# A change to a kernel

A Trainium2 kernel in raw Bass for eight cores. Each change is traced through the code before it is run; then its result is given, and at the end why.

## The inputs

The reference program's inputs, by name, type and shape, before any split over the cores:

~~~text
L0_attn_x: float32 [4, 2048, 2048]
L0_attn_Wkv_d: float32 [512, 2048]
L0_attn_bkv_d: float32 [512]
L0_attn_Wq_d: float32 [512, 2048]
L0_attn_bq_d: float32 [512]
L0_attn_Wk_u: float32 [1024, 512]
L0_attn_bk_u: float32 [1024]
L0_attn_Wq_u: float32 [1024, 512]
L0_attn_bq_u: float32 [1024]
L0_attn_Wv_u: float32 [2048, 512]
L0_attn_bv_u: float32 [2048]
L0_attn_Wrk: float32 [1024, 2048]
L0_attn_brk: float32 [1024]
L0_attn_Wrq: float32 [1024, 512]
L0_attn_brq: float32 [1024]
L0_attn_Wo: float32 [2048, 2048]
L0_attn_bo: float32 [2048]
L0_ffn_norm_w: float32 [2048]
L0_ffn_gate_w: float32 [16, 2048]
L0_ffn_gate_b: float32 [16]
L0_ffn_w1: float32 [16, 4096, 2048]
L0_ffn_b1: float32 [16, 4096]
L0_ffn_w2: float32 [16, 2048, 2048]
L0_ffn_b2: float32 [16, 2048]
~~~

## The kernel

This version passes the check below. Parts that the changes do not touch are left out, as marked.

~~~python
import contextlib
import math
import numpy as np
import concourse.bass as bass
import concourse.mybir as mybir
from concourse.bass_utils import run_bass_kernel_spmd
F32 = mybir.dt.float32
BF16 = mybir.dt.bfloat16
I32 = mybir.dt.int32
U32 = mybir.dt.uint32
AF = mybir.ActivationFunctionType
ALU = mybir.AluOpType
AX = mybir.AxisListType
B, S, E = 4, 2048, 2048
H, LAT, D, R = 16, 512, 128, 64
NEXP, II = 16, 2048
TOK = 1024
# ... lines 18 to 22 left out
CAP = TOK
NROW = NEXP * CAP
SKIP = 131072.0
NTILE = 32 + NEXP - 1
# ... lines 27 to 41 left out
KB = 1024
SEG_A = SBUF_BASE
SEG_B1 = SEG_A + 4 * KB
SEG_B2 = SEG_B1 + 64 * KB
SEG_C = SEG_B2 + 64 * KB
SEG_D = SEG_C + 16 * KB
SEG_E = SEG_D + 32 * KB
# ... lines 49 to 53 left out
def host_prep(inp):
    f32 = np.float32
    T = lambda a: np.ascontiguousarray(np.asarray(a, dtype=f32).T)
# ... lines 57 to 59 left out
    out["wku"] = _slab_pack(T(inp["L0_attn_Wk_u"]), 16, 64)
    out["wqu"] = _slab_pack(T(inp["L0_attn_Wq_u"]), 16, 64)
    out["wrk"] = _slab_pack(T(inp["L0_attn_Wrk"]), 16, 64)
# ... lines 63 to 69 stand in the diff
    out["bku"] = np.ascontiguousarray(np.tile(A("L0_attn_bk_u").reshape(16, 64).T, (2, 1)))
    out["bqu"] = np.ascontiguousarray(A("L0_attn_bq_u").reshape(16, 64).T)
    out["brk"] = np.ascontiguousarray(np.tile(A("L0_attn_brk").reshape(16, 64).T, (2, 1)))
    brq = np.zeros((128, 16), f32)
    brq[64:] = A("L0_attn_brq").reshape(16, 64).T
    out["brq"] = brq
    out["bvu"] = A("L0_attn_bv_u").reshape(1, 2048)
    out["bo"] = A("L0_attn_bo").reshape(1, 2048)
    out["normw"] = A("L0_ffn_norm_w").reshape(1, 2048)
    out["gateb"] = A("L0_ffn_gate_b").reshape(1, 16)
    out["gatew"] = _slab_pack(T(inp["L0_ffn_gate_w"]), 1, 16)
# ... lines 81 to 87 stand in the diff
        w1s[e] = w1p[e].T.reshape(16, 128, 2, 8, 256).transpose(3, 1, 0, 2, 4)
    out["w1s"] = w1s.reshape(16 * 8 * 128, 8192)
    out["b1r"] = np.ascontiguousarray(
        np.asarray(inp["L0_ffn_b1"], dtype=f32)[:, perm].reshape(16, 2, 8, 256).transpose(0, 2, 1, 3)
        .reshape(16, 4096))
# ... lines 93 to 102 left out
    rc = np.concatenate([NROW - CAP * np.arange(16), np.arange(16), tile, tile // 2, tile % 2,
                         128 * np.arange(8)]).astype(f32)
    p = np.arange(128)
    out["rc"] = np.concatenate([np.tile(rc, (128, 1)), p[:, None],
# ... lines 107 to 134 left out
    def up(self):
        self.n += 1
        return self.n
SEM_NAMES = (
# ... lines 139 to 141 left out
    "wh_ld0", "wh_ld1", "p3_ps", "p3_ev", "rp_ps", "rp_done", "qst1", "qst2",
    "wvu_ld", "bvu_ld", "qt_ld0", "qt_ld1", "v_ps", "v_ev", "sc_ps", "nms_rdy", "dd_rdy", "c1_rdy", "ex_rdy",
    "dg_rdy", "tr_ps", "tr_evd", "tr_eva", "pv_ps", "pv_ev", "at_st0", "at_st1",
    "wo_ld0", "wo_ld1", "wo_ld2", "wo_ld3", "bo_ld", "nw_ld", "attw_ld", "x1_ld0", "x1_ld1",
# ... lines 146 to 152 stand in the diff
    "y_ev", "ys_st0", "ys_st1", "ys_st2", "ys_st3", "ys_st4", "ys_st5", "ys_st6", "ys_st7",
    "yk_ld0", "yk_ld1", "acc_ld0", "acc_ld1", "x1r_ld0", "x1r_ld1", "cb_done",
# ... lines 155 to 157 left out
def build_program():
    nc = bass.Bass("TRN2", target_bir_lowering=False)
    gi = lambda name, shape: nc.dram_tensor(name, list(shape), F32, kind="ExternalInput").ap()
    d = {}
    d["xk"] = gi("xk", (SF, E))
    d["cosk"] = nc.dram_tensor("cosk", [128, SF], BF16, kind="ExternalInput").ap()
    d["sink"] = nc.dram_tensor("sink", [128, SF], BF16, kind="ExternalInput").ap()
    for n, shp in [
# ... lines 166 to 172 stand in the diff
                   ("gateb", (1, 16)), ("gatew", (1, 128, 16, 16)),
                   ("b1r", (16, 4096)), ("b2", (16, 2048)),
# ... lines 175 to 180 stand in the diff
    x1D = nc.dram_tensor("x1_scr", [TOK, E], F32, kind="Internal").ap()
    accD = nc.dram_tensor("acc_scr", [TOK, E], F32, kind="Internal").ap()
    tokD = nc.dram_tensor("tok_scr", [NROW + 128, E], BF16, kind="Internal").ap()
    yD = nc.dram_tensor("y_scr", [NTILE * 128, E], F32, kind="Internal").ap()
    attnD = nc.dram_tensor("attn_scr", [2, 128, 16, 512], BF16, kind="Internal").ap()
    qTD = nc.dram_tensor("qt_scr", [16, 128, TOK], BF16, kind="Internal").ap()
    qTDs = nc.dram_tensor("qts_scr", [16, 128, TOK], BF16, kind="Internal").ap()
    psum = nc.alloc_psum_tensor([128, 4096], F32)
    bank = lambda i: psum[:, i * 512:(i + 1) * 512]
    bank_bf = lambda i: psum[:, i * 512:(i + 1) * 512].bitcast(BF16)
    def sb(name, shape, dtype, offset):
        nbytes = int(np.prod(shape[1:])) * mybir.dt.size(dtype)
        assert SBUF_BASE <= offset and offset + nbytes <= SBUF_TOP, (name, offset, nbytes)
        return nc.alloc_sbuf_tensor_at(name, shape=shape, dtype=dtype, offset=offset)
    ident = sb("identb", [128, 128], BF16, SEG_A)
    ident32 = sb("ident32", [128, 128], F32, SEG_A + 256)
    gatew_sb = sb("gatew", [128, 16 * 16], F32, SEG_A + 1280)
    gateb_b = sb("gatebb", [128, 16], F32, SEG_A + 2304)
    stat = sb("stat", [128, 384], F32, SEG_A + 2432)
# ... lines 200 to 229 left out
    qThs = [sb(f"qThs{i}", [128, TOK], BF16, SEG_B1 + 4 * KB + i * 2 * KB) for i in range(2)]
    wvu_sb = sb("wvu", [128, 4 * 2048], BF16, SEG_B1 + 32 * KB)
    v4 = sb("v4", [128, 16 * 512], BF16, SEG_B1 + 48 * KB)
    probsT = [sb("probsT0", [128, 16 * 512], BF16, SEG_D),
              sb("probsT1", [128, 16 * 512], BF16, SEG_B1 + 8 * KB)]
    probs = [sb(f"probs{i}", [128, SF], BF16, SEG_D + 16 * KB + i * 4 * KB) for i in range(2)]
    bvu_b = sb("bvub", [128, 2048], F32, SEG_D + 24 * KB)
# ... lines 237 to 253 stand in the diff
    Mb = sb("Mb", [128, 128], BF16, SEG_R + 512)
    sidx = sb("sidx", [128, 32], I32, SEG_R + 768)
    gk = sb("gk", [128, 32], F32, SEG_R + 896)
    GT32 = stat[0:16, 256:384]
    lowb = sb("lowb", [128, 256], BF16, SEG_E + 26 * KB)
    cmpb = sb("cmpb", [128, 256], BF16, SEG_E + 26 * KB + 512)
    eqb = sb("eqb", [128, 256], BF16, SEG_E + 27 * KB)
    cnt = sb("cnt", [128, 16], F32, SEG_R + 1024)
# ... lines 262 to 283 stand in the diff
    actT = sb("actT", [128, MT * 2048], BF16, SEG_D)
    xr = [sb(f"xr{i}", [128, E], BF16, (SEG_E if i < 2 else SEG_D + 8 * KB) + i * 4 * KB) for i in range(4)]
    afs = [sb(f"afs{i}", [128, 256], F32, SEG_D + 24 * KB + i * KB) for i in range(2)]
    ufs = [sb(f"ufs{i}", [128, 256], F32, SEG_D + 26 * KB + i * KB) for i in range(2)]
    actb = [sb(f"actb{i}", [128, 256], BF16, SEG_D + 28 * KB + i * 512) for i in range(3)]
    yb_at = ([SEG_E + (18 + 2 * i) * KB for i in range(4)] +
             [SEG_C + 12 * KB, SEG_C + 14 * KB, SEG_D + 12 * KB, SEG_D + 14 * KB])
# ... lines 291 to 302 left out
    N_P3 = 96
    N_QT = 128
    def pe_program(e, sm):
# ... lines 306 to 343 left out
        def swapped(g):
            ro = 0 if g % 6 in (1, 3) else 64
            e.wait_ge(sm["p3_ev"], g + 1)
            if g >= 2:
                e.wait_ge(sm["rp_done"], g - 1)
# ... lines 349 to 353 left out
        for h in range(16):
            sl = h % 2
            e.wait_ge(sm[f"wh_ld{sl}"], 64 * (h // 2 + 1))
            for pair in range(2):
# ... lines 358 to 360 left out
                if g >= 3:
                    e.wait_ge(sm["p3_ev"], g - 2)
# ... lines 363 to 385 left out
            for tc in range(2):
                g = 6 * h + 4 + tc
                e.wait_ge(sm["p3_ev"], g - 3)
# ... lines 389 to 427 left out
        def weighted_values(k):
# ... lines 429 to 437 left out
            mm.then_inc(sm["pv_ps"], 1)
        e.wait_ge(sm["p3_ev"], N_P3)
        e.wait_ge(sm["rp_done"], N_P3)
# ... lines 441 to 460 left out
        def p5_rest(i):
            e.wait_ge(sm["t_rdy"], i + 1)
            if i > 0:
                e.wait_ge(sm["acc_rdy"], 4 * i)
            for g in range(4):
                tb = 4 + g % 2
                if g >= 2:
# ... lines 468 to 474 stand in the diff
                mm = e.matmul(bank(6)[:, 0:16], t32T[:, kc * 128:(kc + 1) * 128],
                              gatew_sb[:, kc * 16:(kc + 1) * 16], start=(kc == 0), stop=(kc == 15))
# ... lines 477 to 484 left out
            e.transpose(bank(4)[0:16, 0:128], gates[:, 16 * i:16 * i + 16], ident32[:, :]).then_inc(sm["gt_ps"], 1)
            e.wait_ge(sm["gt_ev"], i + 1)
            e.wait_ge(sm["sidx_rdy"], i + 1)
            for eo in range(4):
                e.matmul(bank(4 + eo), GT32, b2sb[0:16, eo * 512:(eo + 1) * 512],
                         start=True, stop=True).then_inc(sm["b2_ps"], 1)
        e.wait_ge(sm["pv_ev"], 32)
        e.wait_ge(sm["c_sp"], CSP_ALL)
        e.wait_ge(sm["c_pool"], 32)
# ... lines 494 to 507 stand in the diff
                p5_rest(i - 1)
        p5_rest(7)
        e.wait_ge(sm["acc_rdy"], 32)
# ... lines 511 to 513 left out
        mm.then_inc(sm["cnt_ps"], 1)
# ... lines 515 to 542 left out
        e.wait_ge(sm["b1_rdy"], 4)
# ... lines 544 to 588 left out
    def dve_program(e, sm):
        dv, seq = sm["dv"], Count()
        def stats(src):
            for bc in range(4):
                ins = e.bn_stats(out=stat[:, 2 + 6 * bc:8 + 6 * bc], in_=src[:, bc * 512:(bc + 1) * 512])
            ins.then_inc(dv, 1)
            e.wait_ge(dv, seq.up())
            return e.bn_aggr(out=stat[:, 0:2], in_=stat[:, 2:26])
        e.memset(epsb[:, :], EPS).then_inc(sm["c_eps"], 1)
        for kt in range(16):
            p = kt % 2
            e.wait_ge(sm[f"x_ld{p}"], 16 * (kt // 2 + 1))
            stats(xw[p]).then_inc(sm["bn_rdy"], 1)
# ... lines 602 to 604 left out
            e.tensor_scalar(out=xnb[p][:, :], in0=xw[p][:, :], scalar1=stat[:, 0:1],
                            scalar2=stat[:, 27 + 2 * p:28 + 2 * p],
                            op0=ALU.subtract, op1=ALU.mult).then_inc(sm["xn_rdy"], 1)
# ... lines 608 to 619 left out
        def rope_a(g):
# ... lines 621 to 624 left out
            if g >= 2:
                e.wait_ge(sm["rp_done"], g - 1)
            e.wait_ge(sm["p3_ev"], g + 1)
# ... lines 628 to 632 left out
        def rope_b(g, mul_done):
# ... lines 634 to 637 left out
            dst = (krs[g % 3][64:128, :] if r >= 4 else
                   kT[half, h * SF + r * 512: h * SF + (r + 1) * 512])
            e.tensor_add(dst, cosb[g % 2][half, :], rotb[g % 2][half, :]).then_inc(sm["rp_done"], 1)
# ... lines 641 to 676 left out
        def evacuate(n):
            k = n // 4
            if n % 4 == 0 and k >= 2:
                e.wait_ge(sm["pv_ps"], k - 1)
# ... lines 681 to 684 left out
        for hg in range(4):
            if hg > 0:
                e.wait_ge(sm["pv_ps"], 8 * hg)
            for kt in range(16):
                e.wait_ge(sm["v_ps"], hg * 16 + kt + 1)
                e.scalar_tensor_tensor(out=v4[:, kt * 512:(kt + 1) * 512], in0=bank(7), scalar=1.0,
                                       in1=bvu_b[:, hg * 512:(hg + 1) * 512],
                                       op0=ALU.mult, op1=ALU.add).then_inc(sm["v_ev"], 1)
            for j in range(32):
# ... lines 694 to 697 left out
                half_max(n, 1)
                if j > 0:
# ... lines 700 to 744 stand in the diff
            other = lg.unsqueeze(1).to_broadcast([128, 16, 16])
            own = lg.unsqueeze(2).to_broadcast([128, 16, 16])
# ... lines 747 to 750 left out
            e.tensor_mul(eqb[:, :], eqb[:, :], lowb[:, :]).then_inc(dv, 1)
            e.wait_ge(dv, seq.up())
            e.tensor_add(cmpb[:, :], cmpb[:, :], eqb[:, :]).then_inc(dv, 1)
# ... lines 754 to 764 stand in the diff
            e.reduce_sum(out=stat[:, 160:161], in_=eg, axis=AX.X).then_inc(dv, 1)
            e.wait_ge(dv, seq.up())
# ... lines 767 to 772 stand in the diff
            e.tensor_tensor(out=w, in0=rc[:, 0:16], in1=posw[:, 16 * i:16 * i + 16],
                            op=ALU.subtract).then_inc(dv, 1)
            e.wait_ge(dv, seq.up())
            e.tensor_mul(w, w, M).then_inc(dv, 1)
            e.wait_ge(dv, seq.up())
            v8 = stat[:, 32:40]
            e.max(out=v8, in_=w).then_inc(dv, 1)
# ... lines 780 to 804 stand in the diff
        b3 = lambda ap, n_, w_: ap.unsqueeze(1).to_broadcast([128, n_, w_])
        b2 = lambda ap, n_, w_: ap.unsqueeze(2).to_broadcast([128, n_, w_])
        as3 = lambda t, w_: t.rearrange("p (a b) -> p a b", b=w_)
        r_e, r_s, r_half, r_par, r_i = (rc[:, 16:32], rc[:, 32:80], rc[:, 80:128], rc[:, 128:176],
                                        rc[:, 176:184])
        pcol, kmod = rc[:, 184:185], rc[:, 185:186]
# ... lines 811 to 828 left out
        for dst, src in ((ps, pe), (ss, se)):
            e.tensor_mul(as3(sq1[:, 0:256], 16), as3(lowb[:, :], 16), b3(src, 16, 16)).then_inc(dv, 1)
            e.wait_ge(dv, seq.up())
            e.reduce_sum(out=dst, in_=as3(sq1[:, 0:256], 16), axis=AX.X).then_inc(dv, 1)
# ... lines 833 to 844 left out
        e.tensor_tensor(out=both(off)[1], in0=pe, in1=both(lo)[1], op=ALU.subtract).then_inc(dv, 1)
        e.wait_ge(dv, seq.up())
        e.tensor_scalar(out=both(off)[1], in0=both(off)[1], scalar1=2.0, scalar2=None, op0=ALU.mult)
        e.tensor_scalar(out=unit, in0=r_s, scalar1=pairs, scalar2=None, op0=ALU.subtract).then_inc(dv, 1)
# ... lines 849 to 858 left out
        e.tensor_mul(oh[:, :], sq1[:, :], sq2[:, :]).then_inc(dv, 1)
        e.wait_ge(dv, seq.up())
        for dst, src in ((es, re), (ns, rn), (offs, off)):
            e.tensor_mul(as3(sq1[:, :], 32), as3(oh[:, :], 32), b3(src, 48, 32)).then_inc(dv, 1)
            e.wait_ge(dv, seq.up())
            e.reduce_sum(out=dst, in_=as3(sq1[:, :], 32), axis=AX.X).then_inc(dv, 1)
# ... lines 865 to 878 left out
        e.scalar_tensor_tensor(out=xif, in0=row, scalar=-float(NROW), in1=ok, op0=ALU.add,
                               op1=ALU.mult).then_inc(dv, 1)
# ... lines 881 to 890 left out
        for r_, tab, n_ in ((r1, idx1, 8), (r2, idx2, 4)):
            e.scalar_tensor_tensor(out=r_, in0=r_, scalar=-SKIP, in1=val, op0=ALU.add,
                                   op1=ALU.mult).then_inc(dv, 1)
# ... lines 894 to 897 left out
        ins.then_inc(sm["tab_rdy"], 1)
        e.wait_ge(sm["tab_rdy"], 1)
        def result_rows():
# ... lines 901 to 903 left out
            e.tensor_scalar(out=first, in0=ps, scalar1=256.0, scalar2=None, op0=ALU.mult).then_inc(dv, 1)
# ... lines 905 to 907 left out
            e.scalar_tensor_tensor(out=yd, in0=ya, scalar=128.0, in1=in_pairs, op0=ALU.mult,
                                   op1=ALU.subtract).then_inc(dv, 1)
# ... lines 910 to 924 left out
            e.tensor_mul(posw[:, :], posw[:, :], Mb[:, :]).then_inc(dv, 1)
# ... lines 926 to 933 left out
            for k in range(4):
# ... lines 935 to 937 left out
                e.tensor_mul(hit, hit, as3(gates[:, :], 16)).then_inc(dv, 1)
# ... lines 939 to 943 left out
            ins.then_inc(sm["yk_rdy"], 1)
            e.wait_ge(sm["yk_rdy"], 1)
# ... lines 946 to 955 left out
        def product(a):
# ... lines 957 to 960 left out
            e.scalar_tensor_tensor(out=actb[a % 3][:, :], in0=ufs[a % 2][:, :], scalar=1.0,
                                   in1=afs[a % 2][:, :], op0=ALU.add,
                                   op1=ALU.mult).then_inc(sm["act_rdy"], 1)
        e.wait_ge(sm["acc_st"], 128)
# ... lines 965 to 987 left out
        for i in range(8):
            ip = i % 2
            e.wait_ge(sm[f"acc_ld{ip}"], 16 * (i // 2 + 1))
            e.wait_ge(sm[f"yk_ld{ip}"], 64 * (i // 2 + 1))
            for k in range(4):
                e.scalar_tensor_tensor(out=accr[ip][:, :], in0=yk[ip][k][:, :],
                                       scalar=gk[:, 4 * i + k:4 * i + k + 1], in1=accr[ip][:, :],
                                       op0=ALU.mult, op1=ALU.add).then_inc(sm["cb_done"], 1)
                e.wait_ge(sm["cb_done"], 4 * i + k + 1)
            stats(accr[ip]).then_inc(sm["st7_rdy"], 1)
            e.wait_ge(sm["rs7_rdy"], i + 1)
            e.tensor_scalar(out=accr[ip][:, :], in0=accr[ip][:, :], scalar1=stat[:, 0:1],
                            scalar2=stat[:, 27:28], op0=ALU.subtract, op1=ALU.mult).then_inc(dv, 1)
            e.wait_ge(dv, seq.up())
            e.wait_ge(sm[f"x1r_ld{ip}"], 16 * (i // 2 + 1))
            e.tensor_add(x1r[ip][:, :], x1r[ip][:, :], accr[ip][:, :]).then_inc(sm["o_rdy"], 1)
    def act_program(e, sm):
        ac, seq = sm["ac"], Count()
        def rsqrt(dst, src):
            e.activation(out=dst, in_=src, func=AF.Ln, bias=epsb[:, 0:1]).then_inc(ac, 1)
            e.wait_ge(ac, seq.up())
            return e.activation(out=dst, in_=dst, func=AF.Exp, scale=-0.5)
# ... lines 1010 to 1016 left out
        for kt in range(16):
            p = kt % 2
            e.wait_ge(sm["bn_rdy"], kt + 1)
            rsqrt(stat[:, 27 + 2 * p:28 + 2 * p], stat[:, 1:2]).then_inc(sm["rs_rdy"], 1)
# ... lines 1021 to 1024 left out
        for g in range(N_P3):
# ... lines 1026 to 1028 left out
            if g >= 3:
                e.wait_ge(sm["rp_done"], g - 2)
# ... lines 1031 to 1033 left out
            dst, bias = ((krs[g % 3][0:64, :], bqu_sb[0:64, h:h + 1]) if r >= 4 else
# ... lines 1035 to 1038 left out
            e.activation(out=krs[g % 3][ro:ro + 64, :], in_=bank(g % 4)[ro:ro + 64, :], func=AF.Identity,
                         bias=rope_bias[ro:ro + 64, h:h + 1]).then_inc(sm["p3_ev"], 1)
        def evacuate(n):
            k = n // 4
            if n % 4 == 0 and k >= 2:
                e.wait_ge(sm["pv_ps"], k - 1)
# ... lines 1045 to 1049 left out
        def values_out(k):
            e.wait_ge(sm["pv_ps"], k + 1)
            if k >= 2:
                e.wait_ge(sm[f"at_st{k % 2}"], 16 * (k // 2))
            e.copy(out=strip[k % 2][:, :], in_=bank(6)).then_inc(sm["pv_ev"], 1)
        def exponentials(n, half):
# ... lines 1056 to 1059 left out
            e.activation(out=probs[par][:, half * 1024:half * 1024 + 1024],
                         in_=psum[:, half * 1024:half * 1024 + 1024], func=AF.Exp,
                         bias=stat[:, sc + 2 + half:sc + 3 + half], scale=SCALE,
                         accum_out=stat[:, sc + 6 + half:sc + 7 + half]).then_inc(sm["ex_rdy"], 1)
        for n in range(N_QT):
# ... lines 1065 to 1071 left out
                evacuate(n - 1)
            if j % 4 == 1 and j > 1:
                values_out(n // 4 - 1)
# ... lines 1075 to 1095 stand in the diff
            e.copy(out=xT3[:, t * 16:t * 16 + 8, :],
                   in_=bank_bf(6)[:, 0:1024]).then_inc(sm["xt_evA"], 1)
        def act_tile(a, t, q):
            e.wait_ge(sm["at_ps"], a + 1)
            e.copy(out=actT[:, t * 2048 + q * 256: t * 2048 + q * 256 + 256],
                   in_=bank_bf(4 + a % 2)[:, 0:256]).then_inc(sm["at_ev"], 1)
        e.wait_ge(sm["acc_st"], 128)
# ... lines 1103 to 1130 left out
        for i in range(8):
            e.wait_ge(sm["st7_rdy"], i + 1)
            rsqrt(stat[:, 27:28], stat[:, 1:2]).then_inc(sm["rs7_rdy"], 1)
    def pool_program(e, sm):
# ... lines 1135 to 1154 left out
        for h in range(16):
# ... lines 1156 to 1159 left out
            for tc in range(2):
                g = 6 * h + 4 + tc
                rp = g % 3
                cols = slice(tc * 512, (tc + 1) * 512)
                st = sm[f"qst{rp}"]
                e.wait_ge(sm["rp_done"], g + 1)
                e.dma_start(out=qTD[h, :, cols], in_=krs[rp][:, :]).then_inc(st, 16)
                e.dma_start(out=qTDs[h, 0:64, cols], in_=krs[rp][64:128, :]).then_inc(st, 16)
# ... lines 1168 to 1173 stand in the diff
        for r in range(32):
# ... lines 1175 to 1196 stand in the diff
            for part in range(3):
                e.tensor_copy(out=b1h[:, :], in_=b1f[:, :]).then_inc(pl, 1)
                e.wait_ge(pl, pseq.up())
                e.tensor_scalar(out=b1g[:, :], in0=b1h[:, :], scalar1=third[0:48, part:part + 1],
                                scalar2=None, op0=ALU.mult).then_inc(pl, 1)
                e.wait_ge(pl, pseq.up())
                e.tensor_add(b1s[0:48, cols], b1s[0:48, cols], b1g[:, :]).then_inc(pl, 1)
                if part < 2:
                    e.tensor_sub(b1f[:, :], b1f[:, :], b1h[:, :]).then_inc(pl, 1)
# ... lines 1206 to 1211 stand in the diff
        e.reg_mov(last2, 16 * 4 * 128 - 1)
        row_of = lambda tab, c: bass.IndirectOffsetOnAxis(ap=tab[:, c:c + 1].bitcast(U32), axis=0)
        def weight_loads(rnd):
            k, q = ROUNDS[rnd]
            for i, c in enumerate(LEADS[k]):
# ... lines 1217 to 1225 left out
        def gather_tokens(z):
            c = SEQ[z][2]
            if z >= 4:
                e.wait_ge(sm["xt_psA"], z - 3)
                e.wait_ge(sm["xt_psD"], z - 3)
# ... lines 1231 to 1236 stand in the diff
            for k in range(4):
                e.indirect_dma_start(out=tokD[:, :], out_offset=bass.IndirectOffsetOnAxis(
                                         ap=sidx[:, 4 * i + k:4 * i + k + 1].bitcast(U32), axis=0),
                                     in_=trow[i % 2][:, :], in_offset=None,
                                     bounds_check=last_row, oob_is_err=False).then_inc(sm[f"sc_st{i % 2}"], 16)
        e.wait_ge(sm["b2_ps"], 32)
        e.wait_ge(sm["sc_st0"], 256)
        e.wait_ge(sm["sc_st1"], 256)
# ... lines 1245 to 1254 stand in the diff
        for rnd, (k, q) in enumerate(ROUNDS):
            last = ITEM_NO[k, q, len(TILES[k]) - 1]
# ... lines 1257 to 1264 left out
        for i in range(8):
            ip = i % 2
            if i >= 2:
                e.wait_ge(sm["cb_done"], 4 * (i - 1))
            for k in range(4):
                e.indirect_dma_start(out=yk[ip][k][:, :], out_offset=None, in_=yD[:, :],
                                     in_offset=row_of(yrow, 4 * i + k), bounds_check=last_y,
                                     oob_is_err=False).then_inc(sm[f"yk_ld{ip}"], 16)
    def sp_program(e, sm):
        csp = sm["c_sp"]
        e.dma_start(out=ident32[:, :], in_=d["ident"][:, :]).then_inc(csp, 16)
        e.dma_start(out=gatew_sb[:, :], in_=d["gatew"][0].rearrange("p a b -> p (a b)")).then_inc(csp, 16)
        e.dma_start(out=gateb_b[:, :], in_=d["gateb"][0:1, :].to_broadcast([128, 16])).then_inc(csp, 16)
        e.dma_start(out=cosk[:, :], in_=d["cosk"][:, :]).then_inc(csp, 16)
        e.dma_start(out=sink[:, :], in_=d["sink"][:, :]).then_inc(csp, 16)
        for nm, dst in (("bkv", bkv_sb), ("bqd", bqd_sb), ("bku", bku_sb),
                        ("bqu", bqu_sb), ("brk", brk_sb), ("brq", brq_sb)):
            e.dma_start(out=dst[:, :], in_=d[nm][:, :]).then_inc(csp, 16)
# ... lines 1283 to 1291 left out
        e.wait_ge(sm["p3_ps"], N_P3)
        e.wait_ge(sm["rp_done"], N_P3)
        e.wait_ge(sm["qst1"], 48 * 16)
        e.wait_ge(sm["qst2"], 48 * 16)
# ... lines 1296 to 1343 stand in the diff
            if i >= 2:
                e.wait_ge(sm[f"out_st{ip}"], 16 * (i // 2))
            e.dma_start(out=accr[ip][:, :], in_=accD[rows, :]).then_inc(sm[f"acc_ld{ip}"], 16)
            e.dma_start(out=x1r[ip][:, :], in_=x1D[rows, :]).then_inc(sm[f"x1r_ld{ip}"], 16)
# ... lines 1348 to 1352 left out
        e.wait_ge(sm["x1_st0"], 64)
        e.wait_ge(sm["x1_st1"], 64)
        e.wait_ge(sm["acc_st"], 128)
# ... lines 1356 to 1367 left out
        sm = {n: stack.enter_context(nc.semaphore(n)) for n in SEM_NAMES}
# ... lines 1369 to 1384 left out
~~~

## The check

Each version is built for the chip and then run in the instruction-level simulator with its race detector on. The run must end, and the outputs must be finite and agree with the reference within bounds. A version can fail by a data race, a semaphore race, a deadlock, NaN or inf, wrong values, a read of memory that it has not written, or a refusal by the build. The simulator fills memory that was never written with NaN and refuses most reads of bytes that still belong to an earlier tile.

## Change 1, to the kernel above

~~~diff
--- before.py
+++ after.py
@@ -63,7 +63,8 @@
     out["wrq"] = _slab_pack(T(inp["L0_attn_Wrq"]), 16, 64)
     out["wvu"] = _slab_pack(T(inp["L0_attn_Wv_u"]), 1, 2048)
     wo = T(inp["L0_attn_Wo"])
-    out["wo"] = np.ascontiguousarray(wo.reshape(16, 128, 4, 512).transpose(1, 0, 2, 3))
+    import ml_dtypes as _mld
+    out["wo"] = np.ascontiguousarray(wo.reshape(16, 128, 4, 512).transpose(2, 1, 0, 3)).astype(_mld.bfloat16)
     A = lambda k: np.asarray(inp[k], dtype=f32)
     out["bkv"] = np.ascontiguousarray(A("L0_attn_bkv_d").reshape(4, 128).T)
     out["bqd"] = np.ascontiguousarray(A("L0_attn_bq_d").reshape(4, 128).T)
@@ -81,7 +82,6 @@
     w1 = np.asarray(inp["L0_ffn_w1"], dtype=f32)
     perm = np.concatenate([np.arange(0, 2 * II, 2), np.arange(1, 2 * II, 2)])
     w1p = w1[:, perm, :]
-    import ml_dtypes as _mld
     bf16 = _mld.bfloat16
     w1s = np.empty((16, 8, 128, 16, 2, 256), bf16)
     for e in range(16):
@@ -146,7 +146,7 @@
     "wo_ps", "wo_ev", "st5_rdy", "rs5_rdy", "x1_rdy", "t_rdy", "tt_ps", "tt_ev",
     "tr_rdy", "lg_ps", "lg_ev", "ng_rdy", "eg_rdy", "M_rdy", "G_rdy", "pos_ps", "sidx_rdy",
     "gt_ps", "gt_ev", "b2_ld", "b2_ps", "acc_rdy", "x1_st0", "x1_st1", "acc_st",
-    "sc_st0", "sc_st1", "cnt_ps", "tab_rdy", "c_pool", "rt_ld", "tok_z", "yk_rdy",
+    "sc_st0", "sc_st1", "cnt_ps", "tab_rdy", "c_pool", "rt_ld", "th_ld", "tok_z", "yk_rdy",
     "xr_ld0", "xr_ld1", "xr_ld2", "xr_ld3", "xt_psA", "xt_psD", "xt_evA", "xt_evD",
     "w_ld0", "w_ld1", "w_ld2", "w_ld3", "w_ld4", "w_ld5", "w_ld6", "w_ld7",
     "b1_ld", "b1_rdy", "pl", "sel_rdy", "it_ps", "af_rdy", "h_ev", "sf_rdy", "act_rdy", "at_ps", "at_ev",
@@ -166,7 +166,7 @@
                    ("wkv", (1, 128, 16, 512)), ("wqd", (1, 128, 16, 512)),
                    ("wku", (16, 128, 4, 64)), ("wqu", (16, 128, 4, 64)),
                    ("wrk", (16, 128, 16, 64)), ("wrq", (16, 128, 4, 64)),
-                   ("wvu", (1, 128, 4, 2048)), ("wo", (128, 16, 4, 512)),
+                   ("wvu", (1, 128, 4, 2048)),
                    ("bkv", (128, 4)), ("bqd", (128, 4)), ("bku", (128, 16)),
                    ("bqu", (64, 16)), ("brk", (128, 16)), ("brq", (128, 16)),
                    ("bvu", (1, 2048)), ("bo", (1, 2048)), ("normw", (1, 2048)),
@@ -175,6 +175,7 @@
                    ("ident", (128, 128)), ("tri", (128, 128)), ("lower", (1, 256)),
                    ("rc", (128, 186)), ("third", (128, 3)), ("swap", (128, 64))]:
         d[n] = gi(n, shp)
+    d["wo"] = nc.dram_tensor("wo", [4, 128, 16, 512], BF16, kind="ExternalInput").ap()
     for n, rows in (("w1s", 16 * 8 * 128), ("w2s", 16 * 4 * 128)):
         d[n] = nc.dram_tensor(n, [rows, 8192], BF16, kind="ExternalInput").ap()
     out = nc.dram_tensor("out", [TOK, E], F32, kind="ExternalOutput").ap()
@@ -237,17 +238,18 @@
     strip = [sb(f"strip{i}", [128, 512], BF16, SEG_E + 16 * KB + i * KB) for i in range(2)]
     diag = [[sb(f"diag{i}{h}", [128, 128], BF16, SEG_E + 18 * KB + (2 * i + h) * 256) for h in range(2)]
             for i in range(2)]
-    wo_sb = sb("wo", [128, 16 * 4 * 512], BF16, SEG_B1)
+    wo_sb = [sb(f"wo{i}", [128, 16 * 512], BF16, at) for i, at in enumerate(
+        [SEG_B1 + 32 * KB, SEG_B2, SEG_B2 + 16 * KB, SEG_B2 + 32 * KB])]
     bo_b = sb("bob", [128, 2048], F32, SEG_D)
     normw_b = sb("normwb", [128, 2048], F32, SEG_D + 16 * KB)
-    x1b = [sb(f"x1b{i}", [128, E], F32, SEG_B2 + 32 * KB + i * 8 * KB) for i in range(2)]
-    af32 = [sb(f"af32{i}", [128, E], F32, SEG_B2 + 48 * KB + i * 8 * KB) for i in range(2)]
-    xn1b = sb("xn1b", [128, E], F32, SEG_D + 8 * KB)
-    tw = sb("tw", [128, E], F32, SEG_D + 24 * KB)
+    x1b = [sb(f"x1b{i}", [128, E], F32, SEG_B1 + i * 8 * KB) for i in range(2)]
+    af32 = sb("af32", [128, E], F32, SEG_B1 + 48 * KB)
+    xn1b = [sb("xn1b0", [128, E], F32, SEG_D + 8 * KB), sb("xn1b1", [128, E], F32, SEG_B1 + 24 * KB)]
+    tw = [sb("tw0", [128, E], F32, SEG_D + 24 * KB), sb("tw1", [128, E], F32, SEG_B1 + 16 * KB)]
     attw = sb("attw", [128, 16 * 512], BF16, SEG_C)
     trow = [sb(f"trow{i}", [128, E], BF16, SEG_E + i * 4 * KB) for i in range(2)]
-    b2sb = sb("b2sb", [16, 2048], F32, SEG_B2)
-    t32T = sb("t32T", [128, 16 * 128], F32, SEG_E + 18 * KB)
+    b2sb = sb("b2sb", [16, 2048], F32, SEG_B1 + 56 * KB)
+    t32T = sb("t32T", [128, 16 * 128], F32, SEG_B2 + 48 * KB)
     SEG_R = SEG_E + 16 * KB
     trib = sb("trib", [128, 128], BF16, SEG_R)
     onesb = sb("onesb", [128, 128], BF16, SEG_R + 256)
@@ -262,22 +264,22 @@
     xidx = sb("xidx", [128, 48], I32, SEG_R + 1088)
     eqsel = sb("eqsel", [128, 48], F32, SEG_R + 1280)
     idx1 = sb("idx1", [128, 384], I32, SEG_D + 24 * KB + 5632)
-    zero = sb("zero", [128, E], BF16, SEG_E + 8 * KB)
+    zero = sb("zero", [128, E], BF16, SEG_E + 19 * KB)
     yrow = sb("yrow", [128, 32], I32, SEG_D + 24 * KB + 7168)
     ymax = sb("ymax", [128, 64], F32, SEG_D + 24 * KB + 7168 + 128)
     idx2 = sb("idx2", [128, 192], I32, SEG_E + 27 * KB)
     b1s = sb("b1s", [128, 4096], BF16, SEG_E + 8 * KB)
-    rc = sb("rc", [128, 186], F32, SEG_B2 + 8 * KB)
-    third = sb("third", [128, 3], F32, SEG_B2 + 8 * KB + 768)
-    sq1 = sb("sq1", [128, 1536], F32, SEG_B2 + 9 * KB)
-    sq2 = sb("sq2", [128, 1536], F32, SEG_B2 + 48 * KB)
-    oh = sb("oh", [128, 1536], F32, SEG_B2 + 56 * KB)
-    rt = sb("rt", [128, 928], F32, SEG_B2 + 15 * KB)
-    posw = sb("posw", [128, 128], F32, SEG_B2 + 19 * KB)
-    gates = sb("gates", [128, 128], F32, SEG_B2 + 19 * KB + 512)
-    b1f = sb("b1f", [48, 1024], F32, SEG_B2 + 21 * KB)
-    b1g = sb("b1g", [48, 1024], F32, SEG_B2 + 25 * KB)
-    b1h = sb("b1h", [48, 1024], BF16, SEG_B2 + 29 * KB)
+    rc = sb("rc", [128, 186], F32, SEG_B2 + 56 * KB)
+    sq1 = sb("sq1", [128, 1536], F32, SEG_B2)
+    sq2 = sb("sq2", [128, 1536], F32, SEG_B2 + 6 * KB)
+    oh = sb("oh", [128, 1536], F32, SEG_B2 + 12 * KB)
+    rt = sb("rt", [128, 928], F32, SEG_B2 + 57 * KB)
+    posw = sb("posw", [128, 128], F32, SEG_B2 + 61 * KB)
+    gates = sb("gates", [128, 128], F32, SEG_B2 + 61 * KB + 512)
+    b1f = sb("b1f", [48, 1024], F32, SEG_E)
+    b1g = sb("b1g", [48, 1024], F32, SEG_E + 4 * KB)
+    b1h = sb("b1h", [48, 1024], BF16, SEG_E + 23 * KB)
+    third = sb("third", [128, 3], F32, SEG_E + 25 * KB)
     ring = sb("ring", [128, 8 * 8192], BF16, SEG_B1)
     slot_ap = lambda i: ring[:, i * 8192:(i + 1) * 8192]
     xT = sb("xT", [128, MT * 2048], BF16, SEG_C)
@@ -468,7 +470,7 @@
                     e.wait_ge(sm["tt_ev"], 4 * i + g - 1)
                 for j in range(4):
                     mm = e.transpose(bank(tb)[:, j * 128:(j + 1) * 128],
-                                     tw[:, (g * 4 + j) * 128:(g * 4 + j + 1) * 128], ident32[:, :])
+                                     tw[i % 2][:, (g * 4 + j) * 128:(g * 4 + j + 1) * 128], ident32[:, :])
                 mm.then_inc(sm["tt_ps"], 1)
             e.wait_ge(sm["tt_ev"], 4 * i + 4)
             for kc in range(16):
@@ -494,14 +496,14 @@
         e.wait_ge(sm["c_ones"], 1)
         e.wait_ge(sm["b2_ld"], 16)
         for i in range(8):
-            e.wait_ge(sm["attw_ld"], 16 * (i // 4 + 1))
+            e.wait_ge(sm["attw_ld"], 16 * (i // 4 + 2))
             if i > 0:
                 e.wait_ge(sm["wo_ev"], 4 * i)
             for eo in range(4):
                 e.wait_ge(sm[f"wo_ld{eo}"], 16)
                 for h in range(16):
                     mm = e.matmul(bank(eo), attw[:, h * 512 + (i % 4) * 128: h * 512 + (i % 4) * 128 + 128],
-                                  wo_sb[:, (h * 4 + eo) * 512:(h * 4 + eo + 1) * 512],
+                                  wo_sb[eo][:, h * 512:(h + 1) * 512],
                                   start=(h == 0), stop=(h == 15))
                 mm.then_inc(sm["wo_ps"], 1)
             if i > 0:
@@ -700,45 +702,16 @@
                     evacuate(n - 1)
             scales(32 * hg + 31)
             evacuate(32 * hg + 31)
-        def norm(src, dst, k, sig):
-            stats(src).then_inc(sm["st5_rdy"], 1)
-            e.wait_ge(sm["rs5_rdy"], k)
-            return e.tensor_scalar(out=dst[:, :], in0=src[:, :], scalar1=stat[:, 0:1],
-                                   scalar2=stat[:, 27:28], op0=ALU.subtract,
-                                   op1=ALU.mult).then_inc(sig, 1)
-        def p5_chain(i):
-            ip = i % 2
-            if i > 0:
-                e.wait_ge(sm["tt_ps"], 4 * i)
-                e.wait_ge(sm["tr_rdy"], i)
-            norm(af32[ip], tw, 3 * i + 1, dv)
-            e.wait_ge(dv, seq.up())
-            e.wait_ge(sm[f"x1_ld{ip}"], 16 * (i // 2 + 1))
-            e.tensor_add(x1b[ip][:, :], x1b[ip][:, :], tw[:, :]).then_inc(sm["x1_rdy"], 1)
-            e.wait_ge(sm["x1_rdy"], i + 1)
-            if i > 0:
-                e.wait_ge(sm["acc_st"], 16 * i)
-            norm(x1b[ip], xn1b, 3 * i + 2, dv)
-            e.wait_ge(dv, seq.up())
-            stats(xn1b).then_inc(dv, 1)
-            e.wait_ge(dv, seq.up())
-            e.tensor_mul(stat[:, 30:31], stat[:, 0:1], stat[:, 0:1]).then_inc(dv, 1)
-            e.wait_ge(dv, seq.up())
-            e.tensor_add(stat[:, 30:31], stat[:, 30:31], stat[:, 1:2]).then_inc(sm["st5_rdy"], 1)
-            e.wait_ge(sm["rs5_rdy"], 3 * i + 3)
-            e.tensor_scalar_mul(tw[:, :], xn1b[:, :], stat[:, 31:32]).then_inc(dv, 1)
-            e.wait_ge(dv, seq.up())
-            if i == 0:
-                e.wait_ge(sm["nw_ld"], 16)
-            e.tensor_mul(tw[:, :], tw[:, :], normw_b[:, :]).then_inc(sm["t_rdy"], 1)
+        def gate_inputs(i):
             if i > 0:
                 e.wait_ge(sm["lg_ps"], i)
             for g in range(4):
                 e.wait_ge(sm["tt_ps"], 4 * i + g + 1)
                 e.tensor_copy(out=t32T3[:, g * 4:g * 4 + 4, 0:128],
                               in_=bank(4 + g % 2)).then_inc(sm["tt_ev"], 1)
+        def ranks(i):
             e.wait_ge(sm["lg_ps"], i + 1)
-            lg, eg, w = stat[:, 64:80], stat[:, 112:128], stat[:, 40:56]
+            lg, M = stat[:, 64:80], stat[:, 96:112]
             e.tensor_add(lg, bank(6)[:, 0:16], gateb_b[:, :]).then_inc(sm["lg_ev"], 1)
             e.wait_ge(sm["lg_ev"], i + 1)
             e.reduce_max(out=stat[:, 88:89], in_=lg, axis=AX.X, negate=True).then_inc(sm["ng_rdy"], 1)
@@ -754,11 +727,12 @@
             e.wait_ge(dv, seq.up())
             e.reduce_sum(out=stat[:, 144:160], in_=sq(cmpb), axis=AX.X).then_inc(dv, 1)
             e.wait_ge(dv, seq.up())
-            M = stat[:, 96:112]
             e.tensor_scalar(out=M, in0=stat[:, 144:160], scalar1=3.5, scalar2=None,
                             op0=ALU.is_lt).then_inc(dv, 1)
             e.wait_ge(dv, seq.up())
             e.tensor_copy(out=Mb[:, i * 16:i * 16 + 16], in_=M).then_inc(sm["M_rdy"], 1)
+        def gate_weights(i):
+            M, eg = stat[:, 96:112], stat[:, 112:128]
             e.wait_ge(sm["eg_rdy"], i + 1)
             e.tensor_mul(eg, eg, M).then_inc(dv, 1)
             e.wait_ge(dv, seq.up())
@@ -767,6 +741,8 @@
             e.reciprocal(out=stat[:, 161:162], in_=stat[:, 160:161]).then_inc(dv, 1)
             e.wait_ge(dv, seq.up())
             e.tensor_scalar_mul(gates[:, 16 * i:16 * i + 16], eg, stat[:, 161:162]).then_inc(sm["G_rdy"], 1)
+        def rows_of(i):
+            M, w = stat[:, 96:112], stat[:, 40:56]
             e.wait_ge(sm["pos_ps"], i + 1)
             e.tensor_copy(out=posw[:, 16 * i:16 * i + 16], in_=bank(7)[:, 0:16]).then_inc(dv, 1)
             e.wait_ge(dv, seq.up())
@@ -780,25 +756,60 @@
             e.wait_ge(dv, seq.up())
             e.tensor_scalar(out=sidx[:, 4 * i:4 * i + 4], in0=v8[:, 0:4], scalar1=-1.0,
                             scalar2=float(NROW), op0=ALU.mult, op1=ALU.add).then_inc(sm["sidx_rdy"], 1)
+        def add_b2(i):
+            xn = xn1b[i % 2]
             for eo in range(4):
                 e.wait_ge(sm["b2_ps"], 4 * i + eo + 1)
-                e.tensor_add(xn1b[:, eo * 512:(eo + 1) * 512], bank(4 + eo),
-                             xn1b[:, eo * 512:(eo + 1) * 512]).then_inc(sm["acc_rdy"], 1)
+                e.tensor_add(xn[:, eo * 512:(eo + 1) * 512], bank(4 + eo),
+                             xn[:, eo * 512:(eo + 1) * 512]).then_inc(sm["acc_rdy"], 1)
+        def normed(i, k):
+            e.wait_ge(sm["rs5_rdy"], 3 * i + k)
+            return dict(scalar1=stat[:, 0:1], scalar2=stat[:, 27:28], op0=ALU.subtract, op1=ALU.mult)
         e.wait_ge(sm["bo_ld"], 16)
         e.wait_ge(sm["c_pool"], 32)
-        e.wait_ge(sm["rt_ld"], 32)
+        e.wait_ge(sm["rt_ld"], 16)
         e.wait_ge(sm["pv_ps"], 32)
         e.memset(onesb[:, :], 1.0).then_inc(sm["c_ones"], 1)
         for i in range(8):
-            if i > 0:
-                p5_chain(i - 1)
+            ip = i % 2
             for eo in range(4):
                 e.wait_ge(sm["wo_ps"], 4 * i + eo + 1)
-                e.scalar_tensor_tensor(out=af32[i % 2][:, eo * 512:(eo + 1) * 512], in0=bank(eo),
+                e.scalar_tensor_tensor(out=af32[:, eo * 512:(eo + 1) * 512], in0=bank(eo),
                                        scalar=1.0, in1=bo_b[:, eo * 512:(eo + 1) * 512],
                                        op0=ALU.mult, op1=ALU.add).then_inc(sm["wo_ev"], 1)
             e.wait_ge(sm["wo_ev"], 4 * i + 4)
-        p5_chain(7)
+            stats(af32).then_inc(sm["st5_rdy"], 1)
+            if i > 0:
+                gate_inputs(i - 1)
+            if i >= 2:
+                e.wait_ge(sm["tt_ps"], 4 * (i - 1))
+                e.wait_ge(sm["tr_rdy"], i - 1)
+            e.tensor_scalar(out=tw[ip][:, :], in0=af32[:, :], **normed(i, 1)).then_inc(dv, 1)
+            e.wait_ge(dv, seq.up())
+            e.wait_ge(sm[f"x1_ld{ip}"], 16 * (i // 2 + 1))
+            e.tensor_add(x1b[ip][:, :], x1b[ip][:, :], tw[ip][:, :]).then_inc(sm["x1_rdy"], 1)
+            e.wait_ge(sm["x1_rdy"], i + 1)
+            stats(x1b[ip]).then_inc(sm["st5_rdy"], 1)
+            if i > 0:
+                ranks(i - 1)
+            if i >= 2:
+                e.wait_ge(sm["acc_st"], 16 * (i - 1))
+            e.tensor_scalar(out=xn1b[ip][:, :], in0=x1b[ip][:, :], **normed(i, 2)).then_inc(dv, 1)
+            e.scalar_tensor_tensor(out=stat[:, 30:31], in0=stat[:, 1:2], scalar=stat[:, 27:28],
+                                   in1=stat[:, 27:28], op0=ALU.mult, op1=ALU.mult).then_inc(sm["st5_rdy"], 1)
+            e.wait_ge(dv, seq.up())
+            if i > 0:
+                gate_weights(i - 1)
+            if i == 0:
+                e.wait_ge(sm["nw_ld"], 16)
+            e.wait_ge(sm["rs5_rdy"], 3 * i + 3)
+            e.scalar_tensor_tensor(out=tw[ip][:, :], in0=xn1b[ip][:, :], scalar=stat[:, 31:32],
+                                   in1=normw_b[:, :], op0=ALU.mult, op1=ALU.mult).then_inc(sm["t_rdy"], 1)
+            if i > 0:
+                rows_of(i - 1)
+                add_b2(i - 1)
+        for step in (gate_inputs, ranks, gate_weights, rows_of, add_b2):
+            step(7)
         e.wait_ge(sm["cnt_ps"], 1)
         e.tensor_copy(out=cnt[:, :], in_=bank(7)[:, 0:16]).then_inc(dv, 1)
         e.wait_ge(dv, seq.up())
@@ -1075,21 +1086,32 @@
             if j == 31:
                 evacuate(n)
                 values_out(n // 4)
-        for i in range(8):
-            for k, (dst, src) in enumerate(((27, 1), (27, 1), (31, 30))):
-                e.wait_ge(sm["st5_rdy"], 3 * i + k + 1)
-                rsqrt(stat[:, dst:dst + 1], stat[:, src:src + 1]).then_inc(sm["rs5_rdy"], 1)
-            e.wait_ge(sm["t_rdy"], i + 1)
-            if i >= 2:
-                e.wait_ge(sm[f"sc_st{i % 2}"], 64 * (i // 2))
-            e.copy(out=trow[i % 2][:, :], in_=tw[:, :]).then_inc(sm["tr_rdy"], 1)
+        def scale_of(i, k, dst, src):
+            e.wait_ge(sm["st5_rdy"], 3 * i + k)
+            rsqrt(stat[:, dst:dst + 1], stat[:, src:src + 1]).then_inc(sm["rs5_rdy"], 1)
+        def gate_exp(i):
             e.wait_ge(sm["ng_rdy"], i + 1)
             e.activation(out=stat[:, 112:128], in_=stat[:, 64:80], func=AF.Exp,
                          bias=stat[:, 88:89]).then_inc(sm["eg_rdy"], 1)
+        def gates_out(i):
             e.wait_ge(sm["gt_ps"], i + 1)
             if i > 0:
                 e.wait_ge(sm["b2_ps"], 4 * i)
             e.copy(out=GT32, in_=bank(4)[0:16, 0:128]).then_inc(sm["gt_ev"], 1)
+        for i in range(8):
+            scale_of(i, 1, 27, 1)
+            scale_of(i, 2, 27, 1)
+            if i > 0:
+                gate_exp(i - 1)
+            scale_of(i, 3, 31, 30)
+            if i > 0:
+                gates_out(i - 1)
+            e.wait_ge(sm["t_rdy"], i + 1)
+            if i >= 2:
+                e.wait_ge(sm[f"sc_st{i % 2}"], 64 * (i // 2))
+            e.copy(out=trow[i % 2][:, :], in_=tw[i % 2][:, :]).then_inc(sm["tr_rdy"], 1)
+        gate_exp(7)
+        gates_out(7)
         def token_tile(z):
             t = SEQ[z][1]
             e.wait_ge(sm["xt_psA"], z + 1)
@@ -1168,6 +1190,8 @@
                 e.dma_start(out=qTDs[h, 64:128, cols], in_=krs[rp][0:64, :]).then_inc(st, 16)
         e.wait_ge(sm["p3_ps"], N_P3)
         e.dma_start(out=wvu_sb[:, :], in_=flat(d["wvu"][0])).then_inc(sm["wvu_ld"], 16)
+        e.wait_ge(sm["p3_ev"], N_P3)
+        e.wait_ge(sm["rp_done"], N_P3)
         pl, pseq = sm["pl"], Count()
         e.memset(zero[:, :], 0.0).then_inc(pl, 1)
         e.wait_ge(pl, pseq.up())
@@ -1175,22 +1199,9 @@
             e.dma_start(out=tokD[r * 512:(r + 1) * 512, :].rearrange("(p a) c -> p a c", a=4),
                         in_=zero[:, :].unsqueeze(1).to_broadcast([128, 4, E])).then_inc(sm["tok_z"], 16)
         e.dma_start(out=tokD[NROW:NROW + 128, :], in_=zero[:, :]).then_inc(sm["tok_z"], 16)
-        last_row = e.alloc_register("last_row")
-        last_y = e.alloc_register("last_y")
-        e.reg_mov(last_row, NROW)
-        e.reg_mov(last_y, NTILE * 128 - 1)
-        e.wait_ge(sm["pv_ps"], 32)
-        for eo in range(4):
-            e.dma_start(out=wo_sb[:, :].rearrange("p (h e n) -> p h e n", h=16, e=4)[:, :, eo, :],
-                        in_=d["wo"][:, :, eo, :]).then_inc(sm[f"wo_ld{eo}"], 16)
-        e.wait_ge(sm["at_st0"], 256)
-        e.wait_ge(sm["at_st1"], 256)
-        e.dma_start(out=trib[:, :], in_=d["tri"][:, :]).then_inc(sm["c_pool"], 16)
-        e.dma_start(out=lowb[:, :], in_=d["lower"][0:1, :].to_broadcast([128, 256])).then_inc(sm["c_pool"], 16)
-        e.wait_ge(sm["tok_z"], 528)
         e.memset(b1s[:, :], 0.0).then_inc(pl, 1)
         e.wait_ge(pl, pseq.up())
-        e.wait_ge(sm["rt_ld"], 32)
+        e.wait_ge(sm["th_ld"], 16)
         for c in range(4):
             cols = slice(c * 1024, (c + 1) * 1024)
             e.wait_ge(sm["b1_ld"], 48 * (c + 1))
@@ -1206,6 +1217,15 @@
                     pseq.up()
                 e.wait_ge(pl, pseq.up())
             e.nop().then_inc(sm["b1_rdy"], 1)
+        last_row = e.alloc_register("last_row")
+        last_y = e.alloc_register("last_y")
+        e.reg_mov(last_row, NROW)
+        e.reg_mov(last_y, NTILE * 128 - 1)
+        e.wait_ge(sm["pv_ps"], 32)
+        e.wait_ge(sm["at_st0"], 256)
+        e.wait_ge(sm["at_st1"], 256)
+        e.dma_start(out=trib[:, :], in_=d["tri"][:, :]).then_inc(sm["c_pool"], 16)
+        e.dma_start(out=lowb[:, :], in_=d["lower"][0:1, :].to_broadcast([128, 256])).then_inc(sm["c_pool"], 16)
         last1 = e.alloc_register("last1")
         last2 = e.alloc_register("last2")
         e.reg_mov(last1, 16 * 8 * 128 - 1)
@@ -1231,6 +1251,7 @@
             e.indirect_dma_start(out=xr[z % 4][:, :], out_offset=None, in_=tokD[:, :],
                                  in_offset=row_of(xidx, c), bounds_check=last_row,
                                  oob_is_err=False).then_inc(sm[f"xr_ld{z % 4}"], 16)
+        e.wait_ge(sm["tok_z"], 528)
         for i in range(8):
             e.wait_ge(sm["tr_rdy"], i + 1)
             e.wait_ge(sm["sidx_rdy"], i + 1)
@@ -1245,10 +1266,11 @@
         e.wait_ge(sm["tab_rdy"], 1)
         for z in range(4):
             gather_tokens(z)
+        e.wait_ge(sm["x1_st0"], 64)
+        e.wait_ge(sm["x1_st1"], 64)
+        e.wait_ge(sm["acc_st"], 128)
         weight_loads(0)
         weight_loads(1)
-        e.wait_ge(sm["x1_st0"], 64)
-        e.wait_ge(sm["x1_st1"], 64)
         e.wait_ge(sm["yk_rdy"], 1)
         weight_loads(2)
         weight_loads(3)
@@ -1296,48 +1318,65 @@
         e.dma_start(out=bvu_b[:, :], in_=d["bvu"][0:1, :].to_broadcast([128, 2048])).then_inc(sm["bvu_ld"], 16)
         load_q(0)
         load_q(1)
+        e.dma_start(out=third[:, :], in_=d["third"][:, :]).then_inc(sm["th_ld"], 16)
         for k in range(32):
             h, qg = k // 2, k % 2
             if qg == 1 and h + 2 < 16:
                 e.wait_ge(sm["sc_ps"], 16 * h + 16)
                 load_q(h + 2)
             e.wait_ge(sm["pv_ev"], k + 1)
+            if k % 8 == 7 and k < 24:
+                eo = k // 8 + 1
+                e.dma_start(out=wo_sb[eo][:, :],
+                            in_=d["wo"][eo].rearrange("p h n -> p (h n)")).then_inc(sm[f"wo_ld{eo}"], 16)
+            if k == 24:
+                e.dma_start(out=wo_sb[0][:, :],
+                            in_=d["wo"][0].rearrange("p h n -> p (h n)")).then_inc(sm["wo_ld0"], 16)
+                e.wait_ge(sm["at_st0"], 16 * 12)
+                e.wait_ge(sm["at_st1"], 16 * 12)
+                e.dma_start(out=attw[:, 0:12 * 512].rearrange("p (h q) -> p h q", h=12),
+                            in_=attnD[0][:, 0:12, :]).then_inc(sm["attw_ld"], 16)
+            if k % 2 == 1 and k < 8:
+                i = k // 2
+                if i > 0:
+                    e.wait_ge(sm["b1_rdy"], i)
+                for part in range(3):
+                    e.dma_start(out=b1f[16 * part:16 * part + 16, :],
+                                in_=d["b1r"][:, i * 1024:(i + 1) * 1024]).then_inc(sm["b1_ld"], 16)
             e.dma_start(out=attnD[qg, :, h, :], in_=strip[k % 2][:, :]).then_inc(sm[f"at_st{k % 2}"], 16)
         def p5_load(i):
-            if i % 4 == 0:
-                if i > 0:
-                    e.wait_ge(sm["wo_ps"], 4 * i)
+            if i == 0:
+                e.dma_start(out=attw[:, 12 * 512:16 * 512].rearrange("p (h q) -> p h q", h=4),
+                            in_=attnD[0][:, 12:16, :]).then_inc(sm["attw_ld"], 16)
+            if i == 4:
+                e.wait_ge(sm["wo_ps"], 16)
                 e.dma_start(out=attw[:, :].rearrange("p (h q) -> p h q", h=16),
-                            in_=attnD[i // 4]).then_inc(sm["attw_ld"], 16)
+                            in_=attnD[1]).then_inc(sm["attw_ld"], 16)
             if i >= 2:
                 e.wait_ge(sm[f"x1_st{i % 2}"], 16 * (i // 2))
+                e.wait_ge(sm["t_rdy"], i - 1)
             e.dma_start(out=x1b[i % 2][:, :],
                         in_=d["xk"][i * 128:(i + 1) * 128, :]).then_inc(sm[f"x1_ld{i % 2}"], 16)
-        def p5_store(i):
-            rows = slice(i * 128, (i + 1) * 128)
+        def x1_store(i):
             e.wait_ge(sm["x1_rdy"], i + 1)
-            e.dma_start(out=x1D[rows, :], in_=x1b[i % 2][:, :]).then_inc(sm[f"x1_st{i % 2}"], 16)
+            e.dma_start(out=x1D[i * 128:(i + 1) * 128, :], in_=x1b[i % 2][:, :]).then_inc(sm[f"x1_st{i % 2}"], 16)
+        def acc_store(i):
             e.wait_ge(sm["acc_rdy"], 4 * i + 4)
-            e.dma_start(out=accD[rows, :], in_=xn1b[:, :]).then_inc(sm["acc_st"], 16)
+            e.dma_start(out=accD[i * 128:(i + 1) * 128, :], in_=xn1b[i % 2][:, :]).then_inc(sm["acc_st"], 16)
         e.wait_ge(sm["pv_ps"], 32)
         e.dma_start(out=bo_b[:, :], in_=d["bo"][0:1, :].to_broadcast([128, 2048])).then_inc(sm["bo_ld"], 16)
         e.dma_start(out=normw_b[:, :], in_=d["normw"][0:1, :].to_broadcast([128, 2048])).then_inc(sm["nw_ld"], 16)
         e.dma_start(out=b2sb[:, :], in_=d["b2"][:, :]).then_inc(sm["b2_ld"], 16)
         e.dma_start(out=rc[:, :], in_=d["rc"][:, :]).then_inc(sm["rt_ld"], 16)
-        e.dma_start(out=third[:, :], in_=d["third"][:, :]).then_inc(sm["rt_ld"], 16)
         e.wait_ge(sm["at_st0"], 256)
         e.wait_ge(sm["at_st1"], 256)
-        for i in range(8):
-            p5_load(i)
-            if i < 4:
-                if i > 0:
-                    e.wait_ge(sm["b1_rdy"], i)
-                for part in range(3):
-                    e.dma_start(out=b1f[16 * part:16 * part + 16, :],
-                                in_=d["b1r"][:, i * 1024:(i + 1) * 1024]).then_inc(sm["b1_ld"], 16)
-            if i > 0:
-                p5_store(i - 1)
-        p5_store(7)
+        for i in range(10):
+            if i < 8:
+                p5_load(i)
+            if 1 <= i < 9:
+                x1_store(i - 1)
+            if i >= 2:
+                acc_store(i - 2)
         def p7_load(i):
             ip = i % 2
             rows = slice(i * 128, (i + 1) * 128)
~~~

### Trace

1. The diff, hunk by hunk.
- Host: `wo` becomes a bf16 array (4,128,16,512), and the `_mld` import moves up.
- `SEM_NAMES` gains `th_ld`. `d["wo"]` becomes a BF16 DRAM tensor.
- SBUF: `wo_sb` is four 16 KB tiles. `x1b`, `af32`, `xn1b`, `tw`, `b2sb`, `t32T`, `zero`, `rc`, `third`, `sq1`, `sq2`, `oh`, `rt`, `posw`, `gates` and the b1 scratch move; `tw` and `xn1b` become pairs and `af32` single.
- PE: `tw[i % 2]`, `wo_sb[eo]`, and `attw_ld` awaited at `16 * (i // 4 + 2)`.
- DVE: the phase-5 chain is split and pipelined by one tile.
- ACT: the same pipelining.
- Pool: b1 work moves before the attention wait, the wo load leaves, `tok_z` is awaited later, and x1/acc waits precede `weight_loads(0)`.
- SP: wo, attw and b1 loads enter the attention loop, and the store order changes.

2. wo. The row index is h*128+p, so `transpose(2, 1, 0, 3)` gives [eo][p][h][n], and PE reads `wo_sb[eo][:, h * 512:(h + 1) * 512]`. The SP load is bf16 to bf16. A cast would need the GpSimd queue by the Trainium skill's DMA page; none remains. Shapes agree.

3. Does wo1 overwrite live keys? `kT` holds head h at `h * SF`, 4 KB per head, 64 KB in all; its base is left out, but its size fits SEG_B2. At k=7 SP has `pv_ev` 8, so heads 0 to 3 have finished, and wo1 covers 0..16 KB, those heads. k=15 covers heads 4 to 7 and k=23 covers 8 to 11. Under that placement it is ordered by the wait.

4. wo0 lies on `wvu` (SEG_B1+32 KB) and `attw` on SEG_C. At k=24 `pv_ev` 25 has passed, the first value product of hg=3. Its `v4` needed all of that group's matmuls, so `wvu` has its last read. SEG_C's attention tenant is left out; a latent read by those matmuls would be finished too.

5. `attw_ld`. At k=24 stores 0..23 have been issued, 12 per parity; waits of 192 are the full count, so heads 0..11 of `attnD[0]` have landed. `p5_load(0)` adds heads 12..15 after 256 on both. PE needs 32 for tiles 0..3 and 48 afterwards; the third load waits `wo_ps` 16. Each wait equals all increments issued, so no partial count can satisfy it.

6. New phase-5 places. `x1b` (B1 0..16), `tw1` (16..24), `xn1b1` (24..32), `af32` (48..56), `b2sb` (56..64), `t32T` (B2 48..56), `rc`/`rt`/`posw`/`gates` (56..62): rt is 57 KB+3712 B, below 61 KB. Writers wait `pv_ps` 32 first. `sq1`, `sq2`, `oh` cover B2 0..18, on wo1 and wo2, but are first used after `cnt_ps`, hence after every wo matmul. Clean.

7. `stat` columns under pipelining. `stats(af32)` writes 0:26, then `gate_inputs(i - 1)` touches none of them. `ranks` uses 64:80, 88, 96:112, 144:160; `rows_of` uses 32:40 and 40:56. Columns 0 and 27 are read by `tensor_scalar` with `dv` awaited before the next stats. Could ACT overwrite 27 while the column-30 instruction reads it? ACT's next write of 27 needs `st5_rdy` 3(i+1)+1, after DVE waited `rs5_rdy` 3i+3, which depends on that instruction's own increment. Closed. Column 30 is var·rstd², the mean square of a zero-mean row, so the dropped mean term is rounding.

8. `eg` (112:128): ACT's `gate_exp(i)` follows `gates_out(i - 1)`, which needs `gt_ps` i, so tile i-1's gates are finished if PE waits `G_rdy` (line left out). Also `ng_rdy` i+1 follows on DVE. `lg` is rewritten only after DVE passed `eg_rdy`. `M` is last read in `rows_of`, whose product awaits `dv`.

9. Deadlock, trip i=2. DVE evacuates tile 2 and `gate_inputs(1)` needs `tt_ps` 5..8. PE's `p5_rest(1)` follows wo tile 2 and needs `t_rdy` 2 and `acc_rdy` 4, both from DVE trip 1. DVE then needs `rs5_rdy` 7, `x1_ld0` 32 (SP: `x1_st0` 16, `t_rdy` 1), `acc_st` 16 (`acc_store(0)` in SP trip 2, after `x1_rdy` 2). ACT runs scale 1, scale 2, `gate_exp(1)`, scale 3, `gates_out(1)`, matching DVE's production of `st5_rdy` 7, 8, `ng_rdy` 2, `st5_rdy` 9 and `G_rdy` 2. No cycle. Trip 0 skips the i-1 steps; the end runs `step(7)` with `gate_exp(7)` and `gates_out(7)`, and SP trips 8 and 9 store tile 7.

10. Double-buffer reuse. `tw[ip]` waits `tt_ps` 4(i-1) and `tr_rdy` i-1, tile i-2 finished. `xn1b[ip]` waits `acc_st` 16(i-1), tiles 0..i-2 stored; at that point `acc_store(i-1)` cannot exist because `add_b2(i-1)` comes later, so the count is full. `x1b` reload waits both the store and `t_rdy` i-1, covering DVE's last read.

11. b1 early. SP loads chunks at k=1,3,5,7 with `b1_rdy` 0..3; Pool waits `b1_ld` 48(c+1) and `th_ld` 16. Pool's progress here does not need later attention work, so SP's `b1_rdy` waits end. `b1f`/`b1g` (SEG_E 0..8) are later `trow`: ACT's first copy follows DVE's `c_pool` 32, issued after Pool's last `pl` wait. `b1s` (8..16) stays untouched. `zero` (19..23) is clear of `diag` (18..19) and `b1h` (23..25); its reads end before scatters by `tok_z` 528.

12. Does a `krs` store still read bytes that the `zero` or `b1s` memset overwrites? Pool waits `rp_done` and `p3_ev` there, not `qst1`/`qst2`. `krs`'s address is left out, so this stays open. `b1f`, `b1g`, `b1h` and `third` come after SP's `qst` waits, through `th_ld` or SP's own order.

13. Ring. The first loads may cover B1: `x1b`, `tw1`, `xn1b1`, wo0, `af32`, `b2sb`. Pool has `b2_ps` 32, `tab_rdy`, `x1_st0/1` 64 and `acc_st` 128 beforehand. Rounds 2 and 3 follow `yk_rdy`, after the tables in B2 are used. Which slots a round fills is left out. `xr` gathers land on `trow` and `normw`, both finished.

14. Legality: `scalar_tensor_tensor` takes [P,1] fp32 scalars and SBUF tensors from partition 0; `add_b2` has one PSUM input, as the Trainium skill's PSUM page requires. The riskiest new access is the wo load onto live key storage, closed by `e.wait_ge(sm["pv_ev"], k + 1)`. No printed line shows a fault; the residue is the hidden placement in step 12. The forecast is a pass.

Verdict before the run: it passes the check (chance of passing: 80 in 100).

### Result

The version passed the check. It also gave the right result on a Trainium2 chip.

## Why change 1 passed

A near version failed with a data race:

~~~text
RaceCondition: Single-core race (core 0)
WRITE(x1b0_110) without proper synchronization with prior op READ(x1b0_110) which is DVE instruction #2027, but this WRITE is only synchronized with DVE instructions through #2021. The current op is SDMA packets on HWDGE queue of SP (qSPDynamicHW) engines 0,1,2,3,4,5,6,7,8,9,10,11,12,13,14,15 (#118 on engine 0).
[cut]
~~~

From that version to this one:

~~~diff
--- before.py
+++ after.py
@@ -1355,4 +1355,5 @@
             if i >= 2:
                 e.wait_ge(sm[f"x1_st{i % 2}"], 16 * (i // 2))
+                e.wait_ge(sm["t_rdy"], i - 1)
             e.dma_start(out=x1b[i % 2][:, :],
                         in_=d["xk"][i * 128:(i + 1) * 128, :]).then_inc(sm[f"x1_ld{i % 2}"], 16)
~~~

The place that could most easily have broken is the reload of `x1b` in `p5_load(i)`. The rule comes from the code: a completed `x1_st` store proves only that the sum in `x1b` was written and stored. The store waits for `x1_rdy`, while DVE still reads the buffer afterwards in `stats(x1b[ip])` and in the `tensor_scalar` that fills `xn1b[ip]`.

The line that keeps it right is `e.wait_ge(sm["t_rdy"], i - 1)`. The `t_rdy` increment of tile i-2 comes after DVE's `dv` wait on that `tensor_scalar`, so both reads are over.

The near version lacks only this line. Its message names a write of `x1b0` from SP's queue against a DVE read, #2027, with order only through #2021. Likely #2021 is the add that raises `x1_rdy` for tile 0. Counting four `bn_stats`, one `bn_aggr` and the `tensor_scalar` then gives #2027, if waits carry no number.

Before the change the same wait on `x1_st` was enough: `p5_store(i - 2)` ran before `p5_load(i)` and waited for `acc_rdy` 4(i-2)+4, later than the reads. Now `acc_store(i - 2)` follows `p5_load(i)` in the same trip.

The trace in hindsight. Step 10 decided it: "`x1b` reload waits both the store and `t_rdy` i-1, covering DVE's last read". Step 11 is loose in "with `b1_rdy` 0..3": chunk 0 has no wait, which a threshold of 0 amounts to, and the later chunks wait for 1, 2 and 3. Nothing depends on it. Step 14 ranks the wo load as the riskiest access; the near run instead failed on the `x1b` reload that step 10 had closed.

Steps 3, 4, 8, 12 and 13 rested partly on left-out lines: the bases of `kT` and `krs`, the tenant of SEG_C, PE's `G_rdy` wait and the ring slots. The run reported no race or wrong value there, which settles those doubts for the detector; the chip's result was also right.

To carry over. When a store is split from a later store in a pipelined loop, check that the buffer's reload still waits for every engine's last read, not only for the store that emptied it.
